# A change to a kernel

A Trainium2 kernel in raw Bass. Each change is traced through the code before it is run; then its result is given, and at the end why.

## The inputs

The reference program's inputs, by name, type and shape:

~~~text
L0_attn_x: float32 [4, 512, 128]
L0_attn_wq: float32 [128, 128]
L0_attn_wk: float32 [128, 128]
L0_attn_wv: float32 [128, 128]
L0_attn_wgq: float32 [128, 64]
L0_attn_wgk: float32 [128, 64]
L0_attn_wgv: float32 [128, 64]
L0_attn_r_out_w: float32 [64, 128]
L0_attn_gate_local_w: float32 [16, 8]
L0_attn_gate_remote_w: float32 [16, 8]
L0_attn_w_out: float32 [128, 128]
L0_ffn_w_gate: float32 [352, 128]
L0_ffn_w_up: float32 [352, 128]
L0_ffn_w_down: float32 [128, 352]
L1_attn_w_q: float32 [128, 1024]
L1_attn_w_k: float32 [128, 1024]
L1_attn_w_v: float32 [128, 1024]
L1_attn_w_u: float32 [1024, 128]
L1_attn_b_u: float32 [128]
L1_ffn_w1_w: float32 [512, 128]
L1_ffn_w1_s: float32 [512]
L1_ffn_w2_w: float32 [512, 128]
L1_ffn_w2_s: float32 [512]
L1_ffn_h1_w: float32 [512, 512]
L1_ffn_h1_s: float32 [512]
L1_ffn_h2_w: float32 [512, 512]
L1_ffn_h2_s: float32 [512]
L1_ffn_w3_w: float32 [128, 512]
L1_ffn_w3_s: float32 [128]
L2_attn_Wqkv: float32 [128, 384]
L2_attn_Wproj: float32 [128, 128]
L2_attn_lambda_q1: float32 [64]
L2_attn_lambda_k1: float32 [64]
L2_attn_lambda_q2: float32 [64]
L2_attn_lambda_k2: float32 [64]
L2_ffn_Wqkv: float32 [6, 128, 3072]
L2_ffn_q_scale: float32 [6, 64]
L2_ffn_k_scale: float32 [6, 64]
L2_ffn_Wo: float32 [6, 1024, 128]
L2_ffn_ln_g: float32 [6, 128]
L2_ffn_ln_b: float32 [6, 128]
L2_ffn_W1: float32 [6, 128, 682]
L2_ffn_b1: float32 [6, 682]
L2_ffn_W2: float32 [6, 341, 128]
L2_ffn_b2: float32 [6, 128]
L3_attn_A: float32 [128, 16, 16]
L3_attn_Bp: float32 [128, 16]
L3_attn_Cp: float32 [128, 16]
L3_attn_Dp: float32 [128]
L3_attn_Wg: float32 [128, 128]
L3_attn_bg: float32 [128]
L3_attn_gamma: float32 [128]
L3_attn_beta: float32 [128]
L3_ffn_wqkv: float32 [2, 128, 1536]
L3_ffn_q_scale: float32 [2, 64]
L3_ffn_k_scale: float32 [2, 64]
L3_ffn_wo: float32 [2, 512, 128]
L3_ffn_ln_g: float32 [2, 128]
L3_ffn_ln_b: float32 [2, 128]
L3_ffn_w1: float32 [2, 128, 682]
L3_ffn_b1: float32 [2, 682]
L3_ffn_w2: float32 [2, 341, 128]
L3_ffn_b2: float32 [2, 128]
~~~

## The kernel

This version passes the check below. Parts that the changes do not touch are left out, as marked.

~~~python
from contextlib import ExitStack
import numpy as np
import concourse.bass as bass
from concourse import mybir
ALU = mybir.AluOpType
ACT = mybir.ActivationFunctionType
F32 = mybir.dt.float32
BF16 = mybir.dt.bfloat16
U32 = mybir.dt.uint32
X = mybir.AxisListType.X
P = 128
BATCH, SEQ, DIM = 4, 512, 128
TILES = BATCH * SEQ // P
TPB = SEQ // P
# ... lines 15 to 18 left out
        self.sem = stage.sem(name)
        self.per = per
    def at(self, it, k=1):
        return it * self.per + k
# ... lines 23 to 33 left out
        for sem in sems:
            self.nc.sync.sem_clear(sem)
        self.nc.all_engine_barrier()
    def sb(self, name, shape, dt=F32):
        return self.ctx.enter_context(self.nc.sbuf_tensor(f"{self.name}_{name}", shape, dt))
# ... lines 39 to 41 left out
        sem = self.ctx.enter_context(self.nc.semaphore(f"{self.name}_{name}"))
        self.sems.append(sem)
        return sem
    def event(self, name, per=1):
        e = Event(self, name, per)
        self.events.append(e)
        return e
    def restart(self):
        self.clear([e.sem for e in self.events])
def spread(ap, axis, n):
    a = ap.unsqueeze(axis)
    shape = list(a.shape)
    shape[axis] = n
    return a.to_broadcast(shape)
# ... lines 56 to 69 left out
def layer_norm(nc, g, name):
    x, xn, xnT, ident = g["x"], g["xn"], g["xnT"], g["ident"]
    with Stage(nc, name) as st:
# ... lines 73 to 81 left out
        with nc.Fori(0, BATCH) as b:
            with nc.Block() as block:
                @block.vector
                def _(v):
                    for t in range(TPB):
# ... lines 87 to 91 left out
                        v.tensor_scalar(vare[:, t:t + 1], mv[:, t, 1:2], LN_EPS, None, ALU.add).then_inc(stepped.sem, 1)
# ... lines 93 to 135 left out
def transformer(nc, g, dram, name, depth, heads, window, hid, wqkv, qs, ks, wo, ln_g, ln_b, w1, b1, w2, b2):
    HD = 64
    INNER = heads * HD
    NG = heads // 8
# ... lines 140 to 145 left out
    SLOTS = TILES * NG
# ... lines 147 to 150 left out
    tile_of = lambda G: G // NG
    layer_of = lambda t: t // TILES
# ... lines 153 to 158 left out
    wa_job, T_job, T_list = {}, {}, []
    for now, turn, ahead, tail, ffn, last in slots():
        for kind, n in (("q", ahead), ("k", ahead), ("v", ahead)):
            if n is not None:
                wa_job[kind, n] = len(wa_job)
        for kind, n in (("p0", now), ("p1", now), ("gate", ffn), ("up", ffn), ("q", turn), ("k", turn), ("o", now)):
# ... lines 165 to 168 left out
    with Stage(nc, name) as st:
# ... lines 170 to 179 left out
        rot = st.sb("rot", [P, 2, 4, TPB, HD])
# ... lines 181 to 187 left out
        inv = st.sb("inv", [P, 2, 2, 8])
        qn = st.sb("qn", [P, 2, 8, HD])
        ra = st.sb("ra", [P, 2, 2, 8, HD])
        rb = st.sb("rb", [P, 2, 2, 8, HD])
# ... lines 192 to 211 left out
        wa = st.bank("wa", [P, 3, 512])
        T = st.bank("T", [P, 2, 512])
        S = st.bank("S", [P, 2, 512])
# ... lines 215 to 222 left out
        tables = st.event("tables", 6)
        wa_up = st.event("wa_up")
        T_up = st.event("T_up")
        T_in = st.event("T_in")
        squared = st.event("squared", 2)
        summed = st.event("summed", 2)
        floored = st.event("floored", 2)
        inved = st.event("inved", 2)
        normed = st.event("normed", 2)
        cosd = st.event("cosd", 2)
        sind = st.event("sind", 4)
        roped = st.event("roped", 2)
# ... lines 235 to 262 left out
        with nc.Block() as block:
            @block.sync
            def _(sp):
# ... lines 266 to 289 left out
                for G in range(TG):
                    t, gi = divmod(G, NG)
                    if G % SLOTS == 4 and layer_of(t) + 1 < depth:
                        if layer_of(t):
                            sp.wait_ge(tile_done.sem, tile_done.at(layer_of(t) * TILES - 1, 2))
# ... lines 295 to 308 left out
            def _(pool):
# ... lines 310 to 313 left out
                for now, turn, ahead, tail, ffn, last in slots():
                    if ahead is not None:
                        n = ahead
                        for r in range(2):
                            pool.wait_ge(floored.sem, floored.at(n, r + 1))
                            pool.tensor_tensor(inv[:, n % 2, r, :], ssq[:, n % 2, r, :], g["half"][:, 0:8], ALU.pow).then_inc(inved.sem, 1)
# ... lines 320 to 322 left out
                    if ahead is not None:
                        t = tile_of(n)
                        if n % SLOTS == 0:
                            pool.wait_ge(tables.sem, tables.at(layer_of(t), 6))
                        for r in range(2):
                            cos, sin = rot[:, layer_of(t) % 2, 2 * r, t % TPB, :], rot[:, layer_of(t) % 2, 2 * r + 1, t % TPB, :]
                            pool.wait_ge(normed.sem, normed.at(n, r + 1))
                            pool.tensor_tensor(ra[:, n % 2, r], qn[:, r], spread(cos, 1, 8), ALU.mult).then_inc(cosd.sem, 1)
                            pool.tensor_tensor(rb[:, n % 2, r, :, 0:32], qn[:, r, :, 32:64], spread(sin[:, 0:32], 1, 8), ALU.mult).then_inc(sind.sem, 1)
                            pool.tensor_tensor(rb[:, n % 2, r, :, 32:64], qn[:, r, :, 0:32], spread(sin[:, 32:64], 1, 8), ALU.mult).then_inc(sind.sem, 1)
            @block.tensor
            def _(pe):
                def claim(kind, n):
                    if n:
                        if kind == "v":
                            pe.wait_ge(v_in.sem, v_in.at(n - 1))
                        else:
                            pe.wait_ge(normed.sem, normed.at(n - 1, 1 if kind == "q" else 2))
                    return wa[:, wa_job[kind, n] % 3, :]
                def turn_bank(kind, n):
                    j = T_job[kind, n]
                    if j >= 2:
# ... lines 345 to 347 left out
                        elif was == "up":
# ... lines 349 to 352 left out
                def project(kind, n):
                    t, gi = divmod(n, NG)
                    l, (b, lo) = layer_of(t), columns(t)
                    if kind == "q":
                        if n == 0:
                            pe.wait_ge(resid_in, 3)
                        if n % SLOTS == 0:
# ... lines 360 to 393 left out
                def turn_qk(kind, n):
                    r = 0 if kind == "q" else 1
                    pe.wait_ge(roped.sem, roped.at(n, r + 1))
                    bank = turn_bank(kind, n)
                    for j in range(4):
                        m = pe.transpose(bank[:, j * P:(j + 1) * P], ra[:, n % 2, r, 2 * j:2 * j + 2, :].rearrange("p h d -> p (h d)"), ident[:, :])
# ... lines 400 to 416 left out
                def mix_heads(t):
                    l = layer_of(t)
# ... lines 419 to 428 left out
                def gate_up(t):
                    l = layer_of(t)
# ... lines 431 to 437 left out
                def down(t):
                    l = layer_of(t)
# ... lines 440 to 485 left out
            def _(act):
# ... lines 487 to 489 left out
                def square(kind, n):
# ... lines 491 to 494 left out
                    act.activation(sq[:, r].rearrange("p h d -> p (h d)"), wa[:, wa_job[kind, n] % 3, :], ACT.Square).then_inc(squared.sem, 1)
                def turned(kind, n):
                    act.wait_ge(T_up.sem, T_up.at(T_job[kind, n]))
                    return T[:, T_job[kind, n] % 2, :]
# ... lines 499 to 501 left out
                def norm_turned(t):
                    l = layer_of(t)
# ... lines 504 to 509 left out
                def copy_v(n):
                    act.wait_ge(wa_up.sem, wa_up.at(wa_job["v", n]))
                    act.activation(vn[:, n % RV, :, 0:HD], wa[:, wa_job["v", n] % 3, :].rearrange("p (h d) -> p h d", h=8), ACT.Copy).then_inc(v_in.sem, 1)
                for now, turn, ahead, tail, ffn, last in slots():
# ... lines 514 to 529 left out
                    if ffn is not None:
                        act.activation(spare[:, 0:1], g["half"][0:1, 0:1], ACT.Gelu)
                        l = layer_of(ffn)
# ... lines 533 to 552 left out
            def _(v):
                v.memset(resid[64:P, :, 0:1], 0.0).then_inc(resid_in, 1)
                v.wait_ge(c_in, 2 * 16)
                def make_tables(l):
                    v.wait_ge(*qkv_ready(l))
                    for r in range(2):
                        s = scales[:, l % 2, r, :]
                        v.tensor_tensor(rot[:, l % 2, 2 * r], base[:, 2 * r], spread(s, 1, TPB), ALU.mult).then_inc(tables.sem, 1)
                        v.tensor_tensor(rot[:, l % 2, 2 * r + 1, :, 0:32], base[:, 2 * r + 1, :, 0:32], spread(s[:, 32:64], 1, TPB), ALU.mult).then_inc(tables.sem, 1)
                        v.tensor_tensor(rot[:, l % 2, 2 * r + 1, :, 32:64], base[:, 2 * r + 1, :, 32:64], spread(s[:, 0:32], 1, TPB),
                                        ALU.mult).then_inc(tables.sem, 1)
                def sums(kind, n):
                    r = 0 if kind == "q" else 1
                    v.wait_ge(squared.sem, squared.at(n, r + 1))
                    v.tensor_reduce(ssq[:, n % 2, r, :], sq[:, r], X, ALU.add).then_inc(summed.sem, 1)
                    v.wait_ge(summed.sem, summed.at(n, r + 1))
                    v.tensor_scalar(ssq[:, n % 2, r, :], ssq[:, n % 2, r, :], 1e-24, None, ALU.max).then_inc(floored.sem, 1)
                def normalise(kind, n):
                    r = 0 if kind == "q" else 1
                    v.wait_ge(inved.sem, inved.at(n, r + 1))
                    if n:
                        v.wait_ge(sind.sem, sind.at(n - 1, 2 * r + 2))
                    v.tensor_tensor(qn[:, r], wa[:, wa_job[kind, n] % 3, :].rearrange("p (h d) -> p h d", h=8),
                                    spread(inv[:, n % 2, r, :], 2, HD), ALU.mult).then_inc(normed.sem, 1)
                for now, turn, ahead, tail, ffn, last in slots():
                    if last is not None:
                        l, (b, lo) = layer_of(last), columns(last)
                        v.wait_ge(f_up.sem, f_up.at(last))
                        for a in range(2):
                            rows, cols = slice(64 * a, 64 * a + 64), slice(lo + a, lo + a + P)
                            v.scalar_tensor_tensor(out=resid[rows, b, cols], in0=fT[rows], scalar=b_2[rows, l % 2, :],
                                                   in1=resid1[rows, b, cols], op0=ALU.add, op1=ALU.add).then_inc(tile_done.sem, 1)
# ... lines 585 to 591 left out
                    if ahead is not None:
                        if ahead % SLOTS == 0:
                            make_tables(layer_of(tile_of(ahead)))
                        sums("q", ahead)
                    if turn is not None:
                        for r in range(2):
                            v.wait_ge(cosd.sem, cosd.at(turn, r + 1))
                            v.wait_ge(sind.sem, sind.at(turn, 2 * r + 2))
                            v.tensor_tensor(ra[:, turn % 2, r], ra[:, turn % 2, r], rb[:, turn % 2, r], ALU.add).then_inc(roped.sem, 1)
                    if ahead is not None:
                        sums("k", ahead)
                    if tail is not None:
                        b, lo = columns(tail)
                        v.wait_ge(y_up.sem, y_up.at(tail))
                        for a in range(2):
                            rows, cols = slice(64 * a, 64 * a + 64), slice(lo + a, lo + a + P)
                            v.tensor_tensor(resid1[rows, b, cols], yT[rows], resid[rows, b, cols], ALU.add).then_inc(x1_in.sem, 1)
                    if ffn is not None:
                        l, j = layer_of(ffn), T_job["up", ffn]
                        v.wait_ge(T_up.sem, T_up.at(j))
                        for c, (at, size) in enumerate(HC):
                            v.wait_ge(gelu_in.sem, gelu_in.at(ffn, c + 1))
                            v.scalar_tensor_tensor(out=hT[0:size, c, :], in0=T[0:size, j % 2, c * P:(c + 1) * P], scalar=b_1[0:size, l % 2, 0, c:c + 1],
                                                   in1=gg[0:size, c, :], op0=ALU.add, op1=ALU.mult).then_inc(h_in.sem, 1)
# ... lines 616 to 622 left out
                    if tail is not None:
# ... lines 624 to 628 left out
                        v.tensor_scalar(vare[:, :], mv[:, 1:2], LN_EPS, None, ALU.add).then_inc(lnd.sem, 1)
# ... lines 630 to 640 left out
        with nc.Block() as block:
            @block.scalar
            def _(act):
                act.activation(plain[0:64, :, :].rearrange("p t k -> p (t k)").rearrange("p (b s) -> p b s", b=BATCH), resid[0:64, :, 0:SEQ], ACT.Copy).then_inc(plained, 1)
                for k in range(BATCH):
                    act.wait_ge(back_up, k + 1)
                    act.activation(u[:, TPB * k:TPB * k + TPB, :].rearrange("p t c -> p (t c)"), (wa[:, 0], wa[:, 1], T[:, 0], T[:, 1])[k], ACT.Copy)
# ... lines 648 to 651 left out
            def _(pe):
                pe.wait_ge(plained, 2)
                for k in range(BATCH):
                    bank = (wa[:, 0], wa[:, 1], T[:, 0], T[:, 1])[k]
# ... lines 656 to 658 left out
def transformer32(nc, g, dram, name, depth, heads, hid, wqkv, qs, ks, wo, ln_g, ln_b, w1, b1, w2, b2):
    HD, W = 64, 32
    INNER = heads * HD
    NG = heads // 8
# ... lines 663 to 669 left out
    SLOTS = TILES * NG
    TG = depth * SLOTS
    NT = depth * TILES
    ND = 8
    LIFT = 2.0 ** 16
    xnT, u, ident, identb = g["xnT"], g["u"], g["ident"], g["identb"]
    tile_of = lambda G: G // NG
    layer_of = lambda t: t // TILES
# ... lines 678 to 683 left out
    def values(even, mid, ahead):
        return [] if even else [n for n in (mid, ahead) if n is not None]
    wa_job, T_job, T_list = {}, {}, []
    for even, now, turn, mid, ahead, tail, ffn, last in slots():
        for kind, n in [("q", ahead), ("k", ahead)] + [("v", n) for n in values(even, mid, ahead)]:
            if n is not None:
                wa_job[kind, n] = len(wa_job)
        for kind, n in (("q", turn), ("p", now), ("k", turn), ("o", now), ("gate", ffn), ("up", ffn)):
            if n is not None:
                T_job[kind, n] = len(T_list)
                T_list.append((kind, n))
    WA = {"q": 0, "k": 1, "v": 2}
    with Stage(nc, name) as st:
# ... lines 697 to 706 left out
        rot = st.sb("rot", [P, 2, 4, TPB, HD])
        mask = st.sb("mask", [P, 2, KEYS], BF16)
        nothing = st.sb("nothing", [P, 4 * VD])
        resid = st.sb("resid", [P, BATCH, SEQ + 1])
        resid1 = st.sb("resid1", [P, BATCH, SEQ + 1])
        plain = st.sb("plain", [P, TILES, P])
        sq = st.sb("sq", [P, 2, 8, HD])
        ssq = st.sb("ssq", [P, 2, 16, 2])
# ... lines 715 to 721 stand in the diff
        kT = st.sb("kT", [P, NG, 4, W + SEQ])
        vn = st.sb("vn", [P, RV, 2, 4, VD])
        vw = st.sb("vw", [P, 2, NB, 4, VD])
        nmax = st.sb("nmax", [P, 2, 4])
        p = st.sb("p", [P, 4, 2, KEYS])
# ... lines 727 to 738 left out
        wa = st.bank("wa", [P, 3, 512])
        T = st.bank("T", [P, 2, 512])
        S = st.bank("S", [P, 2, 512])
# ... lines 742 to 750 left out
        tables = st.event("tables", 6)
        wa_up = st.event("wa_up")
        T_up = st.event("T_up")
        qT_in = st.event("qT_in")
        kT_in = st.event("kT_in")
        pT_in = st.event("pT_in")
        oT_in = st.event("oT_in")
        squared = st.event("squared", 2)
        summed = st.event("summed", 2)
# ... lines 760 to 771 stand in the diff
        subbed = st.event("subbed")
        exped = st.event("exped")
        weighed = st.event("weighed")
        recip = st.event("recip")
        o_in = st.event("o_in")
        y_up = st.event("y_up")
# ... lines 778 to 796 left out
        with nc.Block() as block:
            @block.sync
            def _(sp):
# ... lines 800 to 825 left out
                for G in range(TG):
                    t, gi = divmod(G, NG)
                    if G % SLOTS == 8 and layer_of(t) + 1 < depth:
                        if layer_of(t):
                            sp.wait_ge(tile_done.sem, tile_done.at(layer_of(t) * TILES - 1, 2))
                        load(layer_of(t) + 1)
# ... lines 832 to 848 left out
            def _(pool):
                pool.memset(w_1[:, :, :, hid:NH * P], 0.0).then_inc(zeroed, 1)
                pool.memset(w_2[:, :, NH - 1, :], 0.0).then_inc(zeroed, 1)
                pool.memset(b_1[:, :, :, NH - 1], 0.0).then_inc(zeroed, 1)
                pool.memset(vn[:, :, :, :, :], 1.0).then_inc(zeroed, 1)
# ... lines 854 to 895 stand in the diff
                    if j >= 2:
                        was, m = T_list[j - 2]
                        if was == "gate":
                            pe.wait_ge(gelu_in.sem, gelu_in.at(m, NH))
                        elif was == "up":
# ... lines 901 to 905 left out
                def project(kind, n):
                    t, gi = divmod(n, NG)
                    l, (b, lo) = layer_of(t), columns(t)
                    if kind == "q":
                        if n == 0:
                            pe.wait_ge(resid_in, 3)
                        if n % SLOTS == 0:
# ... lines 913 to 947 left out
                def turn_qk(kind, n):
                    r, roped = (0, q_roped) if kind == "q" else (1, k_roped)
                    pe.wait_ge(roped.sem, roped.at(n))
                    bank = turn_bank(kind, n)
                    for j in range(4):
                        m = pe.transpose(bank[:, j * P:(j + 1) * P], ra[:, n % 2, r, 2 * j:2 * j + 2, :].rearrange("p h d -> p (h d)"), ident[:, :])
# ... lines 954 to 971 left out
                def mix_heads(t):
                    l = layer_of(t)
# ... lines 974 to 988 left out
                def gate_up(t):
                    l = layer_of(t)
# ... lines 991 to 996 left out
                def down(t):
                    l = layer_of(t)
# ... lines 999 to 1002 left out
                for even, now, turn, mid, ahead, tail, ffn, last in slots():
# ... lines 1004 to 1026 left out
                    else:
                        if now is not None:
                            turn_p(now)
                        if mid is not None:
                            project("v", mid)
# ... lines 1032 to 1044 left out
            def _(act):
# ... lines 1046 to 1048 left out
                def square(kind, n):
# ... lines 1050 to 1053 left out
                    act.activation(sq[:, r].rearrange("p h d -> p (h d)"), wa[:, WA[kind], :], ACT.Square).then_inc(squared.sem, 1)
                def turned(kind, n):
                    act.wait_ge(T_up.sem, T_up.at(T_job[kind, n]))
                    return T[:, T_job[kind, n] % 2, :]
                def exponentials(G):
                    act.wait_ge(subbed.sem, subbed.at(G))
                    act.activation(p.rearrange("p j r k -> p (j r k)"), p.rearrange("p j r k -> p (j r k)"), ACT.Exp).then_inc(exped.sem, 1)
                def roots(n):
                    act.wait_ge(floored.sem, floored.at(n))
                    act.activation(logs[:, n % 2, :], floor_ssq[:, n % 2, :], ACT.Ln, scale=LIFT).then_inc(logged.sem, 1)
                    act.wait_ge(logged.sem, logged.at(n))
                    act.activation(inv[:, n % 2, :], logs[:, n % 2, :], ACT.Exp, scale=-0.5).then_inc(inved.sem, 1)
                def norm_turned(t):
                    l = layer_of(t)
                    if t % TILES == 0:
                        act.wait_ge(*w_ready(l))
                    act.wait_ge(lnT_up.sem, lnT_up.at(t))
                    act.activation(lnT[:, :], lnP, ACT.Identity, bias=lnb[:, l % 2, :], scale=lng[:, l % 2, 0:1]).then_inc(lnT_in.sem, 1)
                def copy_p(G):
# ... lines 1073 to 1081 left out
                def copy_v(n):
                    act.wait_ge(wa_up.sem, wa_up.at(wa_job["v", n]))
                    act.activation(vn[:, n % RV, :, :, 0:HD], wa[:, WA["v"], :].rearrange("p (j r d) -> p r j d", j=4, r=2), ACT.Copy).then_inc(v_in.sem, 1)
                def gelus(t):
                    act.preload_act_table_set("gelu_and_others")
                    l = layer_of(t)
# ... lines 1088 to 1092 left out
                for even, now, turn, mid, ahead, tail, ffn, last in slots():
                    if even:
# ... lines 1095 to 1103 left out
                        if mid is not None:
                            copy_v(mid)
                    else:
# ... lines 1107 to 1116 left out
                        if mid is not None:
                            copy_v(mid)
# ... lines 1119 to 1129 left out
            def _(v):
# ... lines 1131 to 1134 left out
                def make_tables(l):
                    v.wait_ge(*qkv_ready(l))
                    for r in range(2):
                        s = scales[:, l % 2, r, :]
                        v.tensor_tensor(rot[:, l % 2, 2 * r], base[:, 2 * r], spread(s, 1, TPB), ALU.mult).then_inc(tables.sem, 1)
                        v.tensor_tensor(rot[:, l % 2, 2 * r + 1, :, 0:32], base[:, 2 * r + 1, :, 0:32], spread(s[:, 32:64], 1, TPB), ALU.mult).then_inc(tables.sem, 1)
                        v.tensor_tensor(rot[:, l % 2, 2 * r + 1, :, 32:64], base[:, 2 * r + 1, :, 32:64], spread(s[:, 0:32], 1, TPB),
                                        ALU.mult).then_inc(tables.sem, 1)
                def sums(kind, n):
                    r = 0 if kind == "q" else 1
                    v.wait_ge(squared.sem, squared.at(n, r + 1))
                    v.tensor_reduce(ssq[:, n % 2, 8 * r:8 * r + 8, 0], sq[:, r], X, ALU.add).then_inc(summed.sem, 1)
# ... lines 1147 to 1173 stand in the diff
                    for a in range(2):
                        rows, cols = slice(64 * a, 64 * a + 64), slice(lo + a, lo + a + P)
                        v.tensor_tensor(resid1[rows, b, cols], yT[rows], resid[rows, b, cols], ALU.add).then_inc(x1_in.sem, 1)
                def gated(t):
                    l, j = layer_of(t), T_job["up", t]
                    v.wait_ge(T_up.sem, T_up.at(j))
                    for c in range(NH):
                        v.wait_ge(gelu_in.sem, gelu_in.at(t, c + 1))
                        v.scalar_tensor_tensor(out=hT[:, c, :], in0=T[:, j % 2, c * P:(c + 1) * P], scalar=b_1[:, l % 2, 0, c:c + 1],
                                               in1=gg[:, c, :], op0=ALU.add, op1=ALU.mult).then_inc(h_in.sem, 1)
                def add_ffn(t):
                    l, (b, lo) = layer_of(t), columns(t)
                    v.wait_ge(f_up.sem, f_up.at(t))
                    for a in range(2):
                        rows, cols = slice(64 * a, 64 * a + 64), slice(lo + a, lo + a + P)
                        v.scalar_tensor_tensor(out=resid[rows, b, cols], in0=fT[rows], scalar=b_2[rows, l % 2, :],
                                               in1=resid1[rows, b, cols], op0=ALU.add, op1=ALU.add).then_inc(tile_done.sem, 1)
                for even, now, turn, mid, ahead, tail, ffn, last in slots():
                    if ahead is not None and ahead % SLOTS == 0:
                        make_tables(layer_of(tile_of(ahead)))
# ... lines 1194 to 1203 left out
                    if ffn is not None:
                        v.wait_ge(sh2_up.sem, sh2_up.at(ffn))
                        v.bn_stats(stats[:, :], sh2).then_inc(lnd.sem, 1)
                        v.wait_ge(lnd.sem, lnd.at(ffn, 1))
                        v.bn_aggr(mv[:, :], stats[:, :]).then_inc(lnd.sem, 1)
                        v.wait_ge(lnd.sem, lnd.at(ffn, 2))
                        v.tensor_scalar(vare[:, :], mv[:, 1:2], LN_EPS, None, ALU.add).then_inc(lnd.sem, 1)
# ... lines 1211 to 1217 stand in the diff
                        add_ffn(last)
                    if ffn is not None:
                        v.wait_ge(rooted.sem, rooted.at(ffn))
                        v.tensor_scalar(ln[:, :], sh2, mv[:, 0:1], rstd[:, 0:1], ALU.subtract, ALU.mult).then_inc(lnd.sem, 1)
                    if now is not None:
                        out = S[:, :, 0:4 * VD].rearrange("p r (h d) -> p r h d", h=4)
                        v.wait_ge(weighed.sem, weighed.at(now))
                        v.reciprocal(rden[:, :, :], out[:, :, :, HD]).then_inc(recip.sem, 1)
# ... lines 1226 to 1232 stand in the diff
            @block.scalar
            def _(act):
                act.activation(plain[0:64, :, :].rearrange("p t k -> p (t k)").rearrange("p (b s) -> p b s", b=BATCH), resid[0:64, :, 0:SEQ], ACT.Copy).then_inc(plained, 1)
                for k in range(BATCH):
                    act.wait_ge(back_up, k + 1)
                    act.activation(u[:, TPB * k:TPB * k + TPB, :].rearrange("p t c -> p (t c)"), (wa[:, 0], wa[:, 1], T[:, 0], T[:, 1])[k], ACT.Copy)
# ... lines 1239 to 1242 left out
            def _(pe):
                pe.wait_ge(plained, 2)
                for k in range(BATCH):
                    bank = (wa[:, 0], wa[:, 1], T[:, 0], T[:, 1])[k]
# ... lines 1247 to 1249 left out
def attention0(nc, g, d, early):
    H, HD, LH, WIN, LAT = 16, 8, 8, 32, 64
# ... lines 1252 to 1263 left out
    BL, HID, WGU = 16, 352, 3 * DIM
# ... lines 1265 to 1271 left out
    with Stage(nc, "a0", early.sems) as st:
# ... lines 1273 to 1316 left out
        with nc.Block() as block:
# ... lines 1318 to 1371 left out
            def _(v):
                v.tensor_reduce(xl[:, :], xnT[:, :].rearrange("p (n k) -> p n k", k=CHUNK), X, ALU.add).then_inc(pooled, 1)
# ... lines 1374 to 1376 left out
                v.tensor_reduce(wgate[:, :], gprod[:, :, :].rearrange("p a (h e) -> p (a h) e", e=HD), X, ALU.add).then_inc(gated, 1)
# ... lines 1378 to 1380 left out
        for half in range(HALVES):
# ... lines 1382 to 1387 left out
            with nc.Block() as block:
# ... lines 1389 to 1416 left out
                def _(v):
                    for n in range(1, len(FILLS), 2):
                        v.wait_ge(filled.sem, n + 1)
                        dst, src = place(n)
                        if FILLS[n][0] == "k":
                            v.tensor_scalar(dst, src, kone[:, 0:1], None, ALU.add).then_inc(odd_in.sem, 1)
# ... lines 1423 to 1460 left out
            normed = st.event("normed" + hn)
# ... lines 1462 to 1468 left out
            with nc.Block() as block:
                @block.tensor
                def _(pe):
                    def claim(job):
                        k = job_of[job]
                        if k >= 2:
                            kind, n, i = jobs[k - 2]
                            if kind == "out":
                                pe.wait_ge(normed.sem, count(n, i))
                            elif kind == "max":
# ... lines 1479 to 1583 left out
                    def turn_rem(b):
                        bank = claim(("remT", b, 0))
                        pe.wait_ge(normed.sem, count(b * PER, LG - 1))
# ... lines 1587 to 1607 left out
                    for kind, n, k in order:
# ... lines 1609 to 1612 left out
                        elif kind == "shifted":
                            shifted(n, k)
                        elif kind == "weigh":
                            weigh(n)
                        elif kind == "out":
                            turn_out(n, k)
                        elif kind == "max":
                            turn_maxima(n, k)
                        elif kind == "remT":
                            turn_rem(n)
                        elif kind == "rem":
                            remote(n)
                        elif kind == "mixT":
# ... lines 1626 to 1675 left out
                def _(pool):
# ... lines 1677 to 1685 left out
                    for b in range(NB):
# ... lines 1687 to 1689 left out
                        pool.wait_ge(normed.sem, count((b + 1) * PER - 1))
                        if b:
                            pool.wait_ge(T_up.sem, job_of["mixT", b - 1, 0] + 1)
                        pool.tensor_tensor(mix[:, :, :].rearrange("p t m -> p (t m)"), remg[:, :, :, :].rearrange("p t h e -> p (t h e)"),
                                           loc[:, :, :, :].rearrange("p t h e -> p (t h e)"), ALU.add).then_inc(mixed.sem, 1)
                @block.vector
                def _(v):
# ... lines 1697 to 1707 left out
                    def shift(n, c):
# ... lines 1709 to 1711 left out
                        if t < 0:
                            row = gq[:, c, b * SEQ:(b + 1) * SEQ]
                            v.tensor_tensor(row, T[:, k % 2, :], row, ALU.add).then_inc(shift_in.sem, 1)
                        else:
                            rows = Q[:, :, b * SEQ + t * P:b * SEQ + (t + 1) * P]
                            v.tensor_tensor(rows, T[:, k % 2, :].rearrange("p (c q) -> p c q", c=G), rows, ALU.add).then_inc(shift_in.sem, 1)
                    def finish(n, c):
# ... lines 1719 to 1724 left out
                        if seq > 2:
                            v.wait_ge(normed.sem, seq - 2)
                        v.reciprocal(rd, out[:, :, HD]).then_inc(recip.sem, 1)
                        v.wait_ge(recip.sem, seq)
                        if t < 0:
# ... lines 1730 to 1732 left out
                            v.tensor_tensor(dst, out[:, :, 0:HD].rearrange("p (t j) e -> p t j e", j=4),
                                            spread(rd.rearrange("p (t j) -> p t j", j=4), 3, HD), ALU.mult).then_inc(normed.sem, 1)
                        else:
# ... lines 1736 to 1739 left out
                            v.tensor_tensor(loc[:, t, :, :], out[:, :, 0:HD], spread(rg, 2, HD), ALU.mult).then_inc(normed.sem, 1)
                    def round_step(i):
# ... lines 1742 to 1746 left out
                        c, sc, inv = constants[:, 0:size], scale[:, k, 0:size // BL], inverse[:, 0:size // BL]
# ... lines 1748 to 1753 left out
                        elif step == 2:
                            v.reciprocal(inv, sc).then_inc(r_stepped, 1)
                        elif step == 3:
                            v.tensor_tensor(blocks(a), blocks(src), spread(inv, 2, BL), ALU.mult).then_inc(r_stepped, 1)
# ... lines 1758 to 1763 left out
                        else:
                            v.scalar_tensor_tensor(out=a, in0=a, scalar=1.0 - 2.0 ** -24, in1=c, op0=ALU.mult, op1=ALU.add).then_inc(r_stepped, 1)
# ... lines 1766 to 1788 left out
def ffn0(nc, g, early):
    HID, BL = 352, 16
# ... lines 1791 to 1803 left out
    with Stage(nc, "f0") as st:
# ... lines 1805 to 1820 left out
        T_up = st.event("T_up")
# ... lines 1822 to 1829 left out
        with nc.Block() as block:
            @block.vector
            def _(v):
# ... lines 1833 to 1838 left out
                for k in range(UNITS):
# ... lines 1840 to 1845 left out
                    sc, inv = scale[:, lo // BL:(lo + size) // BL], inverse[:, lo // BL:(lo + size) // BL]
# ... lines 1847 to 1852 left out
                    v.scalar_tensor_tensor(out=a, in0=a, scalar=1.0 - 2.0 ** -24, in1=c, op0=ALU.mult, op1=ALU.add).then_inc(shifted.sem, 1)
# ... lines 1854 to 1968 left out
def attention1(nc, g, d, early):
    H, HD = 16, 64
# ... lines 1971 to 1979 left out
    with Stage(nc, "a1", early.sems) as st:
# ... lines 1981 to 2027 left out
        T_up = st.event("T_up")
# ... lines 2029 to 2037 left out
        normed = st.event("normed")
        y_up = st.event("y_up")
        y_in = st.event("y_in")
        with nc.Block() as block:
# ... lines 2042 to 2045 left out
            def _(pe):
# ... lines 2047 to 2092 left out
                def weigh(n):
# ... lines 2094 to 2097 left out
                    if n:
                        pe.wait_ge(normed.sem, n)
# ... lines 2100 to 2111 left out
                def out(n):
                    b, c = divmod(n, PAIRS)
                    pe.wait_ge(normed.sem, n + 1)
# ... lines 2115 to 2136 left out
            def _(act):
# ... lines 2138 to 2153 left out
                for n in range(-4, UNITS + 4):
# ... lines 2155 to 2168 left out
                    if 0 <= n - 1 < UNITS:
                        m = job_of["R", n - 1, 0]
                        act.wait_ge(T_up.sem, m + 1)
                        if n >= 3:
                            act.wait_ge(normed.sem, n - 2)
# ... lines 2174 to 2195 left out
            def _(v):
# ... lines 2197 to 2210 left out
                for n in range(-4, UNITS + 4):
# ... lines 2212 to 2228 left out
                    if 0 <= n - 1 < UNITS:
                        v.wait_ge(R_in.sem, n)
                        v.wait_ge(weighed.sem, n)
                        v.tensor_tensor(oT[:, (n - 1) % 2, :], O[:, :], R[:, (n - 1) % 2, :], ALU.mult).then_inc(normed.sem, 1)
# ... lines 2233 to 2237 left out
                    if 0 <= n - 2 < UNITS and c == PAIRS - 1:
                        v.wait_ge(y_up.sem, b + 1)
                        v.tensor_tensor(s[:, b * TPB:(b + 1) * TPB, :], Y[:, :].rearrange("p (t m) -> p t m", t=TPB), spread(bu[:, :], 1, TPB),
                                        ALU.add).then_inc(y_in.sem, 1)
# ... lines 2242 to 2247 left out
    for kind, b in order:
# ... lines 2249 to 2375 left out
def attention2(nc, g, d, early):
    HD, NQ, NKV = 8, 32, 8
# ... lines 2378 to 2389 left out
    with Stage(nc, "a2", early.sems) as st:
# ... lines 2391 to 2419 left out
        with nc.Block() as block:
# ... lines 2421 to 2463 left out
            def _(v):
# ... lines 2465 to 2468 left out
                v.tensor_reduce(lsum[:, :], lprod[:, :, :], X, ALU.add).then_inc(lamd, 1)
# ... lines 2470 to 2482 left out
        with nc.Block() as block:
# ... lines 2484 to 2517 left out
            def _(v):
                for n in range(1, NF, 2):
# ... lines 2520 to 2525 left out
                    else:
                        v.tensor_scalar(dst, src, kone[:, 0:1], None, ALU.add).then_inc(odd_in.sem, 1)
# ... lines 2528 to 2547 left out
        for kind, u, c in order:
# ... lines 2549 to 2552 left out
        tile_of = lambda h: (TPB - 1 - h // 2, h % 2)
# ... lines 2554 to 2571 left out
        normed = st.event("normed")
        attended = st.event("attended", 2)
        with nc.Block() as block:
            @block.tensor
            def _(pe):
                def claim(kind, u, c):
                    k = job_of[kind, u, c]
                    if k >= 4:
# ... lines 2580 to 2588 left out
                        else:
                            pe.wait_ge(normed.sem, normed.at(m))
# ... lines 2591 to 2667 left out
            def _(act):
# ... lines 2669 to 2675 left out
                for u in range(UNITS + 1):
                    for h in range(8):
# ... lines 2678 to 2686 left out
                        if h == 3 and u:
                            b = job_of["weigh", u - 1, 0]
                            act.wait_ge(B_up.sem, b + 1)
                            if u >= 3:
                                act.wait_ge(normed.sem, normed.at(u - 3))
# ... lines 2692 to 2705 left out
            def _(v):
# ... lines 2707 to 2711 left out
                def shift(u):
# ... lines 2713 to 2715 left out
                    v.tensor_tensor(row, B[:, b % 4, :], row, ALU.add).then_inc(shifted.sem, 1)
                def finish(u):
# ... lines 2718 to 2723 left out
                    v.tensor_tensor(on[:, u % 2].rearrange("p j t e -> p t j e"), out[:, :, :, 0:HD], spread(rden[:, u % 2], 3, HD),
                                    ALU.mult).then_inc(normed.sem, 1)
                    v.wait_ge(normed.sem, normed.at(u))
                    for pair in range(2):
                        at = (2 * kv + pair) * HD
                        v.scalar_tensor_tensor(out=att[:, bl * TPB:(bl + 1) * TPB, at:at + HD], in0=on[:, u % 2, 2 * pair + 1],
                                               scalar=nlam[:, 0:1], in1=on[:, u % 2, 2 * pair], op0=ALU.mult, op1=ALU.add).then_inc(attended.sem, 1)
                def fill(b, n):
# ... lines 2732 to 2735 left out
                    else:
                        v.tensor_scalar(dst, src, kone[:, 0:1], None, ALU.add).then_inc(fill_odd.sem, 1)
# ... lines 2738 to 2793 left out
def attention3(nc, g, d, early):
# ... lines 2795 to 2803 left out
    with Stage(nc, "a3", early.sems) as st:
# ... lines 2805 to 2875 left out
        with nc.Block() as block:
# ... lines 2877 to 2991 left out
            def _(pool):
# ... lines 2993 to 3010 left out
                for k in range(4):
                    pool.wait_ge(scaled.sem, k + 1)
                    tile = ln[:, 4 * k:4 * k + 4, :]
                    pool.tensor_tensor(tile, tile, spread(bet[:, :], 1, 4), ALU.add).then_inc(finished.sem, 1)
            @block.vector
            def _(v):
# ... lines 3017 to 3036 left out
                for k in range(LEVELS + 1):
                    for q in range(4):
# ... lines 3039 to 3044 left out
                        else:
# ... lines 3046 to 3048 left out
                            v.tensor_tensor(part, bank[:, :, 0:BATCH * (CH - far)], part, ALU.add).then_inc(z_in.sem, 1)
                v.wait_ge(y_up, 4)
                y = Y[:, :, :].rearrange("p q x -> p (q x)").rearrange("p (c i) -> p i c", i=T)
                def measure(k):
# ... lines 3053 to 3056 left out
                    v.tensor_scalar(vare[:, 4 * k:4 * k + 4], mv[:, 4 * k:4 * k + 4, 1], LN_EPS, None, ALU.add).then_inc(safe.sem, 1)
# ... lines 3058 to 3086 left out
def between(nc, g, name, gated, out, issue=None, prepare=None):
    x, xn, xnT, s, u, ident = g["x"], g["xn"], g["xnT"], g["s"], g["u"], g["ident"]
    with Stage(nc, name) as st:
# ... lines 3090 to 3097 left out
        added = st.event("added")
# ... lines 3099 to 3108 left out
        with nc.Block() as block:
            @block.sync
            def _(sp):
                if issue is not None:
                    issue(sp)
                if out is not None:
                    for b in range(BATCH):
                        sp.wait_ge(added.sem, b + 1)
# ... lines 3117 to 3156 left out
            def _(v):
                def measure(b):
                    if gated:
                        v.wait_ge(product.sem, b + 1)
                        v.tensor_tensor(tiles(x, b), tiles(x, b), tiles(s, b), ALU.add).then_inc(added.sem, 1)
                    if out is None:
                        if gated:
                            v.wait_ge(added.sem, b + 1)
# ... lines 3165 to 3170 left out
                        v.tensor_scalar(vare[:, b * TPB:(b + 1) * TPB], mv[:, b * TPB:(b + 1) * TPB, 1], LN_EPS, None, ALU.add).then_inc(safe.sem, 1)
# ... lines 3172 to 3234 left out
    H, HD = 16, 64
# ... lines 3236 to 3254 left out
    HD, NKV = 8, 8
# ... lines 3256 to 3342 left out
def rotary_table(window):
# ... lines 3344 to 3352 left out
    cos, sin = np.cos(freqs), np.sin(freqs)
    sin = np.concatenate([-sin[:, :32], sin[:, 32:]], -1)
# ... lines 3355 to 3427 left out
~~~

## The check

Each version is built for the chip and then run in the instruction-level simulator with its race detector on. The run must end, and the outputs must be finite and agree with the reference within bounds. A version can fail by a data race, a semaphore race, a deadlock, NaN or inf, wrong values, a read of memory that it has not written, or a refusal by the build. The simulator fills memory that was never written with NaN and refuses most reads of bytes that still belong to an earlier tile. The race detector takes semaphore waits and drains, with what follows from them, as order. Queue order serves between TensorE's matmuls and transposes, except in the row-tile case below; on another engine it does not order a compute instruction's write after an earlier compute instruction's read, whatever the distance. It also counts as data races, when nothing orders them, two engines on one PSUM bank and 32-partition quadrant, reads included; two matmuls from different row tiles of one tiling mode into one bank and quadrant; and two Pool instructions in which different Q7 cores both read or both write the same 16 partitions, the cores being counted from each operand's start partition. A wait on an engine's compute instruction covers its earlier compute instructions. Most reads of SBUF or PSUM bytes last written under another tensor's name are refused, padding included.

## Change 1, to the kernel above

~~~diff
--- before.py
+++ after.py
@@ -715,7 +715,6 @@
         floor_ssq = st.sb("floor_ssq", [P, 2, 16])
         logs = st.sb("logs", [P, 2, 16])
         inv = st.sb("inv", [P, 2, 16])
-        kn = st.sb("kn", [P, 8, HD])
         ra = st.sb("ra", [P, 2, 2, 8, HD])
         rb = st.sb("rb", [P, 2, 2, 8, HD])
         qT = st.sb("qT", [P, 2, 4, P])
@@ -760,12 +759,12 @@
         floored = st.event("floored")
         logged = st.event("logged")
         inved = st.event("inved")
-        normed = st.event("normed")
         q_rot = st.event("q_rot", 3)
         k_rot = st.event("k_rot", 3)
         q_roped = st.event("q_roped")
         q_added = st.event("q_added")
         k_roped = st.event("k_roped")
+        k_added = st.event("k_added")
         v_in = st.event("v_in")
         scored = st.event("scored")
         maxed = st.event("maxed")
@@ -854,42 +853,29 @@
                 pool.memset(nothing[:, :], 0.0).then_inc(zeroed, 1)
                 pool.memset(kT[:, :, :, :], 0.0).then_inc(zeroed, 1)
                 pool.memset(resid1[:, :, 0:1], 0.0).then_inc(zeroed, 1)
-                def rotate_keys(n):
-                    t = tile_of(n)
-                    cos, sin = rot[:, layer_of(t) % 2, 2, t % TPB, :], rot[:, layer_of(t) % 2, 3, t % TPB, :]
-                    if n % SLOTS == 0:
-                        pool.wait_ge(tables.sem, tables.at(layer_of(t), 6))
-                    pool.wait_ge(normed.sem, normed.at(n))
-                    if n >= 2:
-                        pool.wait_ge(T_up.sem, T_up.at(T_job["k", n - 2]))
-                    pool.tensor_tensor(ra[:, n % 2, 1], kn[:, :], spread(cos, 1, 8), ALU.mult).then_inc(k_rot.sem, 1)
-                    pool.tensor_tensor(rb[:, n % 2, 1, :, 0:32], kn[:, :, 32:64], spread(sin[:, 0:32], 1, 8), ALU.mult).then_inc(k_rot.sem, 1)
-                    pool.tensor_tensor(rb[:, n % 2, 1, :, 32:64], kn[:, :, 0:32], spread(sin[:, 32:64], 1, 8), ALU.mult).then_inc(k_rot.sem, 1)
+                def join_and_scale(kind, n):
+                    r, rotated, added, roped = (0, q_rot, q_added, q_roped) if kind == "q" else (1, k_rot, k_added, k_roped)
+                    pool.wait_ge(rotated.sem, rotated.at(n, 3))
+                    pool.tensor_tensor(ra[:, n % 2, r], ra[:, n % 2, r], rb[:, n % 2, r], ALU.add).then_inc(added.sem, 1)
+                    pool.wait_ge(added.sem, added.at(n))
+                    pool.wait_ge(inved.sem, inved.at(n))
+                    pool.tensor_tensor(ra[:, n % 2, r], ra[:, n % 2, r], spread(inv[:, n % 2, 8 * r:8 * r + 8], 2, HD), ALU.mult).then_inc(roped.sem, 1)
                 for even, now, turn, mid, ahead, tail, ffn, last in slots():
                     if ffn is not None:
                         pool.wait_ge(lnd.sem, lnd.at(ffn, 3))
                         pool.tensor_tensor(rstd[:, :], vare[:, :], g["half"][:, 0:1], ALU.pow).then_inc(rooted.sem, 1)
-                    if mid is not None:
-                        rotate_keys(mid)
-                        pool.wait_ge(k_rot.sem, k_rot.at(mid, 3))
-                        pool.tensor_tensor(ra[:, mid % 2, 1], ra[:, mid % 2, 1], rb[:, mid % 2, 1], ALU.add).then_inc(k_roped.sem, 1)
                     if ahead is not None:
-                        pool.wait_ge(q_rot.sem, q_rot.at(ahead, 3))
-                        pool.tensor_tensor(ra[:, ahead % 2, 0], ra[:, ahead % 2, 0], rb[:, ahead % 2, 0], ALU.add).then_inc(q_added.sem, 1)
-                        pool.wait_ge(q_added.sem, q_added.at(ahead))
-                        pool.wait_ge(inved.sem, inved.at(ahead))
-                        pool.tensor_tensor(ra[:, ahead % 2, 0], ra[:, ahead % 2, 0], spread(inv[:, ahead % 2, 0:8], 2, HD), ALU.mult).then_inc(q_roped.sem, 1)
+                        join_and_scale("q", ahead)
+                        join_and_scale("k", ahead)
             @block.tensor
             def _(pe):
                 def claim(kind, n):
                     if n:
                         if kind == "v":
                             pe.wait_ge(v_in.sem, v_in.at(n - 1))
-                        elif kind == "k":
-                            pe.wait_ge(normed.sem, normed.at(n - 1))
                         else:
-                            pe.wait_ge(squared.sem, squared.at(n - 1, 1))
-                            pe.wait_ge(q_rot.sem, q_rot.at(n - 1, 3))
+                            rotated = q_rot if kind == "q" else k_rot
+                            pe.wait_ge(rotated.sem, rotated.at(n - 1, 3))
                     return wa[:, WA[kind], :]
                 def turn_bank(kind, n):
                     j = T_job[kind, n]
@@ -1147,27 +1133,21 @@
                 def floor(n):
                     v.wait_ge(summed.sem, summed.at(n, 2))
                     v.tensor_reduce(floor_ssq[:, n % 2, :], ssq[:, n % 2, :, :], X, ALU.max).then_inc(floored.sem, 1)
-                def rotate_queries(n):
+                def rotate(kind, n):
+                    r, rotated = (0, q_rot) if kind == "q" else (1, k_rot)
                     t = tile_of(n)
-                    cos, sin = rot[:, layer_of(t) % 2, 0, t % TPB, :], rot[:, layer_of(t) % 2, 1, t % TPB, :]
-                    raw = wa[:, WA["q"], :].rearrange("p (h d) -> p h d", h=8)
-                    v.wait_ge(squared.sem, squared.at(n, 1))
+                    cos, sin = rot[:, layer_of(t) % 2, 2 * r, t % TPB, :], rot[:, layer_of(t) % 2, 2 * r + 1, t % TPB, :]
+                    raw = wa[:, WA[kind], :].rearrange("p (h d) -> p h d", h=8)
+                    v.wait_ge(squared.sem, squared.at(n, r + 1))
                     if n % SLOTS == 0:
                         v.wait_ge(tables.sem, tables.at(layer_of(t), 6))
                     if n >= 2:
-                        v.wait_ge(T_up.sem, T_up.at(T_job["q", n - 2]))
-                    v.scalar_tensor_tensor(out=ra[:, n % 2, 0], in0=spread(cos, 1, 8), scalar=LIFT ** 0.5, in1=raw, op0=ALU.mult, op1=ALU.mult).then_inc(q_rot.sem, 1)
-                    v.scalar_tensor_tensor(out=rb[:, n % 2, 0, :, 0:32], in0=spread(sin[:, 0:32], 1, 8), scalar=LIFT ** 0.5, in1=raw[:, :, 32:64],
-                                           op0=ALU.mult, op1=ALU.mult).then_inc(q_rot.sem, 1)
-                    v.scalar_tensor_tensor(out=rb[:, n % 2, 0, :, 32:64], in0=spread(sin[:, 32:64], 1, 8), scalar=LIFT ** 0.5, in1=raw[:, :, 0:32],
-                                           op0=ALU.mult, op1=ALU.mult).then_inc(q_rot.sem, 1)
-                def normalise_keys(n):
-                    v.wait_ge(inved.sem, inved.at(n))
-                    if n:
-                        v.wait_ge(k_rot.sem, k_rot.at(n - 1, 3))
-                    v.scalar_tensor_tensor(out=kn[:, :], in0=spread(inv[:, n % 2, 8:16], 2, HD), scalar=LIFT ** 0.5,
-                                           in1=wa[:, WA["k"], :].rearrange("p (h d) -> p h d", h=8),
-                                           op0=ALU.mult, op1=ALU.mult).then_inc(normed.sem, 1)
+                        v.wait_ge(T_up.sem, T_up.at(T_job[kind, n - 2]))
+                    v.scalar_tensor_tensor(out=ra[:, n % 2, r], in0=spread(cos, 1, 8), scalar=LIFT ** 0.5, in1=raw, op0=ALU.mult, op1=ALU.mult).then_inc(rotated.sem, 1)
+                    v.scalar_tensor_tensor(out=rb[:, n % 2, r, :, 0:32], in0=spread(sin[:, 0:32], 1, 8), scalar=LIFT ** 0.5, in1=raw[:, :, 32:64],
+                                           op0=ALU.mult, op1=ALU.mult).then_inc(rotated.sem, 1)
+                    v.scalar_tensor_tensor(out=rb[:, n % 2, r, :, 32:64], in0=spread(sin[:, 32:64], 1, 8), scalar=LIFT ** 0.5, in1=raw[:, :, 0:32],
+                                           op0=ALU.mult, op1=ALU.mult).then_inc(rotated.sem, 1)
                 def add_heads(t):
                     b, lo = columns(t)
                     v.wait_ge(y_up.sem, y_up.at(t))
@@ -1211,7 +1191,7 @@
                     if ahead is not None:
                         sums("q", ahead)
                     if ahead is not None:
-                        rotate_queries(ahead)
+                        rotate("q", ahead)
                         sums("k", ahead)
                         floor(ahead)
                     if last is not None:
@@ -1226,7 +1206,7 @@
                         v.wait_ge(recip.sem, recip.at(now))
                         v.tensor_tensor(o.rearrange("p j r d -> p r j d"), out[:, :, :, 0:HD], spread(rden[:, :, :], 3, HD), ALU.mult).then_inc(o_in.sem, 1)
                     if ahead is not None:
-                        normalise_keys(ahead)
+                        rotate("k", ahead)
         plained = st.sem("plained")
         back_up = st.sem("back_up")
         with nc.Block() as block:
~~~

### Trace

1. The hunks, in order, all in `transformer32`.
 - `kn`, [P, 8, 64] fp32, 2048 bytes per partition, is removed.
 - Event `normed` is removed and `k_added` is added, so the semaphore count is unchanged.
 - Pool: `rotate_keys` and the `mid` block are removed. `join_and_scale` runs for "q" and then "k" of `ahead`, over `ra`, `rb` and `inv`.
 - PE `claim`: "q" waits only on `q_rot`, and "k" waits on `k_rot` instead of `normed`. These are banks `wa[:, 0]` and `wa[:, 1]`.
 - DVE: `rotate(kind, n)` replaces `rotate_queries` and `normalise_keys`. It reads `wa` and `rot` and writes `ra` and `rb`.
 - DVE loop: `rotate("q", ahead)` stays early, and `rotate("k", ahead)` stands last, where `normalise_keys` stood.

2. Arithmetic. The old key path formed k·inv·256 and rotated it. The new one forms 256·k·cos and 256·k·sin, adds them, and multiplies by `inv[:, n % 2, 8:16]`. The scale is constant over the 64 elements of a head, and the rotation mixes only elements of one head, so the two agree up to rounding. `inv` is exp(-0.5·ln(2^16·floor)) and carries 1/256, which `LIFT ** 0.5` = 256 cancels once. Table rows: for k, `2 * r` = 2 and `2 * r + 1` = 3, as `rotate_keys` used. The half swap (0:32 from 32:64 and back) matches. The values hold.

3. Operands. `scalar_tensor_tensor` takes the broadcast `rot` from SBUF and `raw` from PSUM, so only one tensor input is in PSUM. The Trainium skill's PSUM page allows one such input for VectorE. The output is fp32 in SBUF. Pool touches `ra`, `rb` and `inv`, all SBUF, and no PSUM. Each operand starts at partition 0, so every Q7 core keeps its own 16 partitions. Legal.

4. Bank `wa[:, 1]`. Is each handover ordered? ACT squares it and increments `squared`. DVE `rotate("k", n)` waits `squared.at(n, 2)` = 2n+2, which comes after both squares. It then reads three times, ending at `k_rot` 3n+3. PE for n+1 waits `k_rot.at(n, 3)` = 3n+3. For n=0 that is 3, for n=1 it is 6. ACT and DVE never overlap on the bank, and PE follows both.
 For q, the dropped `squared` wait is implied: DVE waited `squared.at(n, 1)` before incrementing `q_rot`. Closed.

5. `ra[:, n % 2, 1]` and `rb[:, n % 2, 1]`. At n=0 and 1 the slots are fresh. At n=2, DVE waits `T_up.at(T_job["k", 0])`. PE transposed key 0 only after `k_roped.at(0)` = 1, which Pool's final multiply raises after its reads of `rb`. So Pool's accesses and PE's read both precede the overwrite. The same holds for n=3 against 1, and for the last n. Within n, Pool waits `k_rot` 3n+3, then its own `k_added` n+1 before the in-place multiply. Those are per-event counters, each raised by a single engine. No semaphore race appears.

6. Tables. `rotate` waits `tables.at(layer, 6)` only when n is the first of a layer; later n follow on the same DVE queue. An overwrite of `rot[:, l % 2]` by layer l+2 is preceded by the `T_up` waits that DVE makes for keys. Those chain through PE, `k_roped` and Pool back to `k_rot` of the older layer, so the final reads two layers back are covered.

7. Deadlock. `rotate("k", ahead)` waits for key `ahead - 2` to be turned. The loop tuple suggests turn = ahead - 2, but `slots()` is not printed. If that turn is in the same slot, its T jobs run "q", "p", "k", "o". DVE has already waited `weighed.at(now)` and issued all its other work of the slot. PE's turn of k needs `k_roped` of an earlier slot and the bank two jobs back, whose release comes from earlier work. Pool issues its `rstd` before both joins, and join "k" needs only `k_rot` and `inved` of the same slot. `inved` follows `floored`, issued before DVE's last step. PE's claim for k(n) needs `k_rot` of n-1, from the end of the preceding slot. No arrow points to a later slot in the printed lines.

8. `inv[:, n % 2, 8:16]`. Its key reader was DVE and is now Pool. Does ACT's `Exp` into `inv` for n follow Pool's key read for n-2? ACT waits `floored.at(n)` and `logged`. DVE reaches floor(n) after `rotate("q", n)`, which waits the turn of q n-2, hence `q_roped.at(n - 2)`. In Pool's order that increment stands before join "k" of n-2, so it does not cover the key read.
 `rooted` waits cannot cover it before `ffn` is live, as at n=2.
 What remains is ACT or PE order. If ACT takes the turned key n-2 (`turned` waits `T_up`, after `k_roped`) before `roots(n)`, or PE turns it before projecting k(n), the read is ordered. If `turn` is ahead-1, the wait for `q_roped.at(n - 1)` covers it as well. Those loop bodies are left out, so this place is neither shown closed nor shown broken.

9. Names. No printed `transformer32` line outside the diff uses `kn` or `normed`; the other `normed` uses belong to other functions. Every byte of `ra` and `rb` that Pool reads is written by DVE's three instructions: 64 columns for `ra`, 32+32 for `rb`. No unwritten read.

10. Weighing. Banks, rings, values and wait cycles close on printed lines. The riskiest new access is Pool's key read of `inv` against ACT's rewrite two groups later. The line nearest to closing it is `pe.wait_ge(roped.sem, roped.at(n))` in `turn_qk`, carried to ACT by `T_up` if the key turn is consumed before `roots`. If that order is absent, the failure would be a data race at about n=2. With no printed line showing the break, the forecast leans to a pass, with a data race as the main alternative.

Verdict before the run: it passes the check (chance of passing: 60 in 100).

### Result

The version failed with a data race.

~~~text
RaceCondition: Single-core race (core 0)
WRITE(t2_inv) without proper synchronization with prior op READ(t2_inv) which is Pool instruction #266, but this WRITE is only synchronized with Pool instructions through #264.
Prior Instruction I-20323 :  PL TensorTensor wait:S[t2_inved]>=1 out=[dt.float32@t2_ra_set+512:[[2048, 128], [1, 512]]] in=[dt.float32@t2_ra_set+512:[[2048, 128], [1, 512]], dt.float32@t2_inv_set+8:[[32, 128], [1, 8], [0, 64]]] op=AluOpType.mult  update:S[t2_k_roped]++1
Current Instruction I-45690 : ACT Activation wait:S[t2_logged]>=3 out=[dt.float32@t2_inv_set:[[32, 128], [1, 16]]] in=[dt.float32@t2_logs_set:[[32, 128], [1, 16]], 0, -0.5, 0] func=ActivationFunctionType.Exp  update:S[t2_inved]++1
~~~

## Trying a fix

Step 8 found the place and left it open. `S[t2_logged]>=3` makes the write `roots(2)`; Pool #266 is the key multiply of group 0, and the cover through #264 fits its query multiply. ACT needs `k_roped.at(n - 2)` before rewriting `inv`.

~~~diff
--- before.py
+++ after.py
@@ -1049,4 +1049,6 @@
                     act.activation(logs[:, n % 2, :], floor_ssq[:, n % 2, :], ACT.Ln, scale=LIFT).then_inc(logged.sem, 1)
                     act.wait_ge(logged.sem, logged.at(n))
+                    if n >= 2:
+                        act.wait_ge(k_roped.sem, k_roped.at(n - 2))
                     act.activation(inv[:, n % 2, :], logs[:, n % 2, :], ACT.Exp, scale=-0.5).then_inc(inved.sem, 1)
                 def norm_turned(t):
~~~

The count n - 1 is raised by Pool's key multiply of n - 2, the last reader of that `inv` slot, so every rewrite follows both reads. That multiply needs only work of earlier groups, so the wait should close no cycle. No space or semaphore is added. The remaining risk is a fault hidden behind the first, most likely in the left-out `slots()` order around the moved key waits of DVE. Chance of passing: 86 in 100.

The patched version passed the check.

The run confirms that the one added wait closes the reported race, and no second fault or deadlock shows in the simulator; the patched version was not run on a chip. It cures the fault with the reading instruction's own increment and no wider order. The overlap that it forbids, of ACT's `Exp` for n with Pool's key multiply of n - 2, is the race itself, and the whole change is kept. ACT need not make this wait itself: the same wait made by DVE before `floor(n)` would reach ACT through `floored`. That form was not run.

## Why change 1 failed

A write needs a wait that covers an earlier read on another engine, directly or through other engines, and a wait on a compute instruction covers that instruction and its engine's earlier compute instructions, not that engine's later ones. That a wait covers the earlier ones comes from the check's text; that here the later one was not covered is shown by the message, "only synchronized with Pool instructions through #264". The Trainium skill's overview page calls unsynchronised concurrent access to one memory a real hazard. On a chip nothing orders the pair; whether the late read would actually lose is not run.

Before the change, `normalise_keys` read the key half of `inv` on DVE, so DVE's later `floored` increment, for which ACT waits, covered it.

The trace in hindsight. Step 8 derived that the q chain stops before the k read, then left the place "neither shown closed nor shown broken". Step 10 turned that into a lean to a pass, "With no printed line showing the break". The printed path was already short, and closure rested on left-out loop bodies; the run shows that they did not supply it.

The removed lines showed what had protected the slot: a key read on DVE at the end of its slot, ahead of the `floored` increment that ACT waits for. No step set that protection beside the new one; step 8 noted only the change of reader.

Step 7's finding on deadlock rested in part on an inferred `slots()`, so step 10 said too much when it wrote that the wait cycles "close on printed lines". The patched version passed without a deadlock.

Step 10's "at about n=2" was right.

To carry over. When a read of a double-buffered tile moves to another engine, find the wait that ordered the old read before the slot's rewrite. Then follow the rewriter's waits, direct or through other engines, to the new reader's own increment or that of a later compute instruction or drain of its engine, since a wait on an earlier instruction of that engine does not cover it.
